# A change to a kernel

A Trainium2 kernel in raw Bass for eight cores. Each change is traced through the code before it is run; then its result is given, and at the end why.

## The inputs

From the reference program:

~~~python
kernel_name = 'mk_recurrent_d1_jaxref_1024_2ee045'
def setup_inputs(seed: int = 0):
    np.random.seed(seed)
    _w = jnp.asarray
    def _L0_attn_setup():
        import jax, jax.numpy as jnp
        import numpy as np
        import math
        H = 16
        N_EMBD = 1024
        EPS = 1e-05
        key = jax.random.key(seed)
        ks = jax.random.split(key, 6)
        B, T, C = (2, 2048, 1024)
        x = jax.random.normal(ks[0], (B, T, C), dtype=jnp.float32)
        s = 0.02
        Wq = jax.random.normal(ks[1], (C, N_EMBD), dtype=jnp.float32) * s
        Wk = jax.random.normal(ks[2], (C, N_EMBD), dtype=jnp.float32) * s
        Wv = jax.random.normal(ks[3], (C, N_EMBD), dtype=jnp.float32) * s
        Wo = jax.random.normal(ks[4], (N_EMBD, C), dtype=jnp.float32) * s
        return {'x': x, 'Wq': Wq, 'bq': jnp.zeros((N_EMBD,), jnp.float32), 'Wk': Wk, 'bk': jnp.zeros((N_EMBD,), jnp.float32), 'Wv': Wv, 'bv': jnp.zeros((N_EMBD,), jnp.float32), 'Wo': Wo, 'bo': jnp.zeros((C,), jnp.float32), 'gamma': jnp.ones((C,), jnp.float32), 'beta': jnp.zeros((C,), jnp.float32)}
    _L0_attn_in = _L0_attn_setup()
    def _L0_ffn_setup():
        import jax, jax.numpy as jnp
        import numpy as np
        DIM = 1024
        HIDDEN = 3072
        SCALE = 1.0 / 127.0
        def _dequant(w_int, dtype):
            return w_int.astype(dtype) * jnp.asarray(SCALE, dtype)
        key = jax.random.key(seed)
        k_x, k_g, k_u, k_d = jax.random.split(key, 4)
        x = jax.random.normal(k_x, (4, 2048, DIM), dtype=jnp.float32)
        w_gate = jax.random.randint(k_g, (HIDDEN, DIM), -127, 128, dtype=jnp.int32)
        w_up = jax.random.randint(k_u, (HIDDEN, DIM), -127, 128, dtype=jnp.int32)
        w_down = jax.random.randint(k_d, (DIM, HIDDEN), -127, 128, dtype=jnp.int32)
        return {'x': x, 'w_gate': w_gate, 'w_up': w_up, 'w_down': w_down}
    _L0_ffn_in = _L0_ffn_setup()
    _d = {
        "L0_attn_x": _L0_attn_in["x"],
        "L0_attn_Wq": _L0_attn_in["Wq"],
        "L0_attn_bq": _L0_attn_in["bq"],
        "L0_attn_Wk": _L0_attn_in["Wk"],
        "L0_attn_bk": _L0_attn_in["bk"],
        "L0_attn_Wv": _L0_attn_in["Wv"],
        "L0_attn_bv": _L0_attn_in["bv"],
        "L0_attn_Wo": _L0_attn_in["Wo"],
        "L0_attn_bo": _L0_attn_in["bo"],
        "L0_attn_gamma": _L0_attn_in["gamma"],
        "L0_attn_beta": _L0_attn_in["beta"],
        "L0_ffn_w_gate": _L0_ffn_in["w_gate"],
        "L0_ffn_w_up": _L0_ffn_in["w_up"],
        "L0_ffn_w_down": _L0_ffn_in["w_down"],
    }
    _x0 = _d["L0_attn_x"]
    _d["L0_attn_x"] = jax.random.normal(jax.random.fold_in(jax.random.key(seed), 1), (16, 2048, 1024), dtype=_x0.dtype)
    del _x0
    return _d
~~~

## The kernel

This version passes the check below. Parts that the changes do not touch are left out, as marked.

~~~python
import numpy as np
import ml_dtypes
from contextlib import ExitStack
import concourse.bass as bass
import concourse.mybir as mybir
from concourse.bass_utils import run_bass_kernel_spmd
F32 = mybir.dt.float32
BF16 = mybir.dt.bfloat16
I32 = mybir.dt.int32
AF = mybir.ActivationFunctionType
AL = mybir.AluOpType
AX = mybir.AxisListType
NB = 2
T = 2048
D = 1024
HID = 3072
NHC = 24
NHG = 8
def A(t, off, dims):
    return bass.AP(t, off, [list(d) for d in dims])
def build_program():
    nc = bass.Bass("TRN2", target_bir_lowering=False)
    x_in = nc.dram_tensor("x", [NB, T, D], F32, kind="ExternalInput")
# ... lines 24 to 31 stand in the diff
    heads_in = nc.dram_tensor("heads", [128, 128], BF16, kind="ExternalInput")
    pick_in = nc.dram_tensor("pick", [128, 2], F32, kind="ExternalInput")
    idf_in = nc.dram_tensor("identf", [128, 128], F32, kind="ExternalInput")
    y_out = nc.dram_tensor("y", [NB, T, D], F32, kind="ExternalOutput")
    scr_gu = nc.dram_tensor("scr_gu", [NHC, 128, 2048], BF16)
    scr_wd = nc.dram_tensor("scr_wd", [NHC // 2, 128, 2048], BF16)
    scr_wo = nc.dram_tensor("scr_wo", [2, 128, 8, D], BF16)
    scr_o = nc.dram_tensor("scr_o", [2, NB, D, T], BF16)
    ctx = ExitStack()
    def SB(n, s, d):
        return ctx.enter_context(nc.sbuf_tensor(n, s, d))
    def PS(n, s, d):
        return ctx.enter_context(nc.psum_tensor(n, s, d))
    def sem(n):
        return ctx.enter_context(nc.semaphore(n))
    MEM = SB("mem", [128, 204 * 256], F32)
    tri_s = SB("tri_s", [128, 128], F32)
    idf_s = SB("idf_s", [128, 128], F32)
    one_f = SB("one_f", [128, 128], F32)
# ... lines 51 to 57 stand in the diff
        o = int(kb * 256)
        return MEM[:, o:o + n]
    def b16(kb, n):
        o = int(kb * 256)
        return MEM[:, o:o + n // 2].bitcast(BF16)
    XN = b16(0, 16 * T)
    xn4 = XN.rearrange("p (h dc t) -> p h dc t", h=2, dc=8)
    def xn(part, dc, lo, n):
        o = (part * 8 + dc) * T + lo
        return XN[:, o:o + n]
    xt = [f32(128 + 4 * i, 1024) for i in range(3)]
    xnt = [f32(140 + 4 * i, 1024) for i in range(2)]
    st6 = [tiny[:, 0:12], tiny[:, 12:24]]
    mv = [tiny[:, 24:26], tiny[:, 26:28]]
    lnv = [tiny[:, 28:29], tiny[:, 29:30]]
    rs = [tiny[:, 30:31], tiny[:, 31:32]]
# ... lines 74 to 93 stand in the diff
    PK = tiny[:, 54:56]
    NEGM = [tiny[:, 56:58], tiny[:, 58:60]]
    AVB, SUMB, PJ = pb[4], pb[5], [pb[6], pb[7]]
# ... lines 97 to 102 left out
    vecs = [gamb, betb, bob]
# ... lines 104 to 114 left out
    wgu = [b16(184, 2048), b16(188, 2048), b16(152, 2048), b16(156, 2048)]
    wdt = [b16(192, 2048), b16(196, 2048)]
    ld_const = sem("ld_const")
    v_const = sem("v_const")
    ld_x = [sem("ld_x%d" % i) for i in range(3)]
    v_bn = sem("v_bn")
    v_mv = sem("v_mv")
    a_ln = sem("a_ln")
    a_rs = sem("a_rs")
    v_xn = sem("v_xn")
# ... lines 125 to 138 stand in the diff
    t_n = sem("t_n")
    v_rd = sem("v_rd")
    v_x = sem("v_x")
    t_x = sem("t_x")
# ... lines 143 to 149 stand in the diff
    t_av = sem("t_av")
    a_fl = sem("a_fl")
# ... lines 152 to 158 stand in the diff
    ld_ot = [sem("ld_ot0"), sem("ld_ot1")]
    t_op = sem("t_op")
    v_oe = sem("v_oe")
# ... lines 162 to 181 left out
    STEPS = [(qb, a) for qb in range(4) for a in range(0, 4 * qb + 4, 2)]
    ND = len(STEPS)
    PER_B = ND * NHG
    def tiles(d):
        qb, a = STEPS[d]
        out = []
        for st in (a, a + 1):
            lo = max(qb * 512, st * 128)
            for hh in range(2):
                out.append((st, hh, lo, qb * 512 + 512 - lo))
        return out
    def diag(d):
        qb, a = STEPS[d]
        return a >= 4 * qb
    def fill(pair, b, first):
# ... lines 197 to 202 left out
        if vload:
            seq += [(0, ("W", "v", vset, 0)), (0, ("W", "v", vset, 1))]
# ... lines 205 to 207 left out
        elif k < 6:
            groups += [("v", vset, 4 * (k % 2) + i) for i in range(4)]
        n = 0
        for gi, g in enumerate(groups):
            total = 48 if g[0] == "v" else 24
            cost = 0.5 if g[0] == "v" else 1.0
            for m in range(total):
                seq.append((cost, ("F", g, m, m + 1, m + 1 == total)))
                if m == total // 2 and 1 <= gi <= 8:
                    seq.append((0, ("N", pair, gi - 1)))
                if m == total // 2 and gi == 9:
                    seq.append((0, ("X", pair)))
            if gi == 3 and pair + 1 < NHG:
                seq.append((0, ("W", "k", pair + 1, 0)))
            if gi == 7:
                if pair + 1 < NHG:
                    seq.append((0, ("W", "q", pair + 1, 0)))
        if len(groups) == 8:
            seq += [(1e-3, ("N", pair, 7)), (1e-3, ("X", pair))]
        return seq
    def joined(events):
        out = []
        for e in events:
            if e[0] == "F" and out and out[-1][0] == "F" and out[-1][1] == e[1] and out[-1][3] == e[2]:
                out[-1] = ("F", e[1], out[-1][2], e[3], e[4])
            else:
                out.append(e)
        return out
    def attention_order(b):
# ... lines 237 to 242 stand in the diff
        def flush():
# ... lines 244 to 254 stand in the diff
                seq = [(0, ("W", "o", k, 0))] + seq
            mm = [s for s in seq if s[0] != 1e-3]
            tail = [s[1] for s in seq if s[0] == 1e-3]
# ... lines 258 to 269 stand in the diff
                    spent += mm[at][0]
# ... lines 271 to 287 stand in the diff
    NW = [len(w) for w in WITEMS]
    def w_source(e):
        if e[1] == "o":
            return A(wo_in, e[2] * D, [[8 * D, 128], [1, D]])
        if e[1] == "v":
            return A(wv_in, (e[2] * 2 + e[3]) * 131072, [[1024, 128], [1, 1024]])
        return A(wqk_in, ({"q": 0, "k": 1}[e[1]] * NHG + e[2]) * 131072, [[1024, 128], [1, 1024]])
    kq_done, v_done = [], []
    g = 0
    for b in range(NB):
        at = {}
        for e in ORDER[b]:
            if e[0] == "F" and e[4]:
                g += 1
                at[e[1]] = g
        kq_done.append([at[("q", k, 3)] for k in range(NHG)])
        v_done.append([at[("v", k // 2, 7)] for k in range(NHG)])
    LASTD = [max(d for d in range(ND) if STEPS[d][0] == qb) for qb in range(4)]
    DIAGS = sum(diag(d) for d in range(ND))
    def mk_done(J):
        return 4 * (J // ND * DIAGS + sum(diag(d) for d in range(J % ND)))
    with nc.Block() as block:
        @block.sync
        def _(e):
            for dst, src in ((tri_s, tri_in), (heads_s, heads_in), (pick_s, pick_in),
                             (idf_s, idf_in), (bqk_s, bqk_in)):
                e.dma_start(out=dst[:, :], in_=src[:, :]).then_inc(ld_const, 16)
            iw = 0
            for b in range(NB):
                if b:
                    e.wait_ge(v_o2, b * 16)
# ... lines 319 to 325 stand in the diff
                    if tt >= 3:
# ... lines 327 to 357 stand in the diff
                    if ev[0] == "E2":
                        k, qb = ev[1], ev[2]
# ... lines 360 to 366 stand in the diff
                e.wait_ge(st_o[0], (b + 1) * 16 * 32)
                e.wait_ge(st_o[1], (b + 1) * 16 * 32)
                e.wait_ge(t_av, (b + 1) * PER_B)
                e.wait_ge(st_wo, 8 * 32)
                for i in range(3):
                    e.dma_start(out=vecs[i], in_=A(vec_in, i * D, [[0, 128], [1, D]])).then_inc(ld_vec, 16)
                for p in range(2):
                    e.dma_start(out=wosl[p], in_=A(scr_wo, p * D * D,
                                                   [[8 * D, 128], [1, 8 * D]])).then_inc(ld_wo, 16)
                for tt in range(16):
# ... lines 377 to 379 left out
                    for p in range(2):
                        e.dma_start(out=ofm[p][s].rearrange("p (dc j) -> p dc j", dc=8),
                                    in_=A(scr_o, (p * NB + b) * D * T + tt * 128,
                                          [[T, 128], [128 * T, 8], [1, 128]])).then_inc(ld_ot[s], 16)
                e.wait_ge(v_s, (b + 1) * 16)
                if b == 0:
                    e.wait_ge(cast_w, 16 * 9)
                for tb in range(8):
                    for hc in range(NHC):
# ... lines 389 to 392 left out
                        e.dma_start(out=wgu[s], in_=A(scr_gu, hc * 128 * 2048,
                                                      [[2048, 128], [1, 2048]])).then_inc(ld_gu[s], 16)
                    for h2 in range(NHC // 2):
# ... lines 396 to 399 left out
                        elif n >= 2:
                            e.wait_ge(t_dl, (b * 8 + tb) * 4)
                        e.dma_start(out=wdt[s], in_=A(scr_wd, h2 * 128 * 2048,
                                                      [[2048, 128], [1, 2048]])).then_inc(ld_wd[s], 16)
                    for s in range(2):
                        tt = tb * 2 + s
                        n = b * 16 + tt
                        if n >= 2:
                            e.wait_ge(v_o2, n - 1)
                        e.dma_start(out=xt2[s], in_=A(x_in, (b * T + tt * 128) * D,
# ... lines 410 to 466 stand in the diff
            e.wait_ge(v_const, 4)
            r = 0
            nn = 0
            J = 0
            q = 0
            iw = 0
            need_rd = [0, 0]
            need_neg = [0, 0]
            w_at = {"k": 0, "q": 0, "v": 0, "o": 0}
            for b in range(NB):
                for tt in range(16):
                    n = b * 16 + tt
                    e.wait_ge(v_xn, n + 1)
                    for g in range(2):
# ... lines 481 to 485 left out
                        for j in range(4):
                            dc = g * 4 + j
                            ins = e.transpose(pb[m % 6][:, j * 128:(j + 1) * 128],
# ... lines 489 to 491 left out
                for ev in ORDER[b]:
                    if ev[0] == "W":
                        iw += 1
                        w_at[ev[1]] = iw
                    elif ev[0] == "F":
# ... lines 497 to 505 stand in the diff
                            half, mm = divmod(m, 24)
                            wp, xp = ((0, 0), (0, 1), (1, 0))[mm // 8]
                            dc = mm % 8
                            if kind == "v":
                                ins = e.matmul(bank[:, half * 256:half * 256 + 256],
                                               xn(xp, dc, (2 * i + half) * 128, 128),
                                               WS["v"][wp][:, dc * 256:dc * 256 + 256],
                                               start=(mm == 0), stop=(mm == 23))
                            else:
                                ins = e.matmul(bank[:, 0:512], WS[kind][wp][:, dc * 128:dc * 128 + 128],
                                               xn(xp, dc, i * 512, 512), start=(mm == 0), stop=(mm == 23))
                        if last:
                            ins.then_inc(t_pj, 1)
                            r += 1
# ... lines 520 to 525 stand in the diff
                        need_rd[x] = nn
# ... lines 527 to 533 stand in the diff
                        need_neg[x] = nx
                    elif ev[0] == "S":
                        _, k, d = ev
                        (K0, K1), (Q0, Q1) = KQ[k % 2]
                        if d == 0:
                            e.wait_ge(v_pl, kq_done[b][k])
                        for t0 in (0, 2):
                            if J:
                                e.wait_ge(a_ex, 4 * (J - 1) + t0 + 2)
                            for i, (kx, qx) in enumerate(((K0, Q0), (K0, Q1), (K1, Q0))):
                                for t in (t0, t0 + 1):
                                    st, hh, lo, N = tiles(d)[t]
                                    rr = slice(hh * 64, hh * 64 + 64)
                                    ins = e.matmul(pb[t][:, 0:N], kx[rr, st * 128:st * 128 + 128],
                                                   qx[rr, lo:lo + N], start=(i == 0), stop=(i == 2),
                                                   tile_position=(hh * 64, 0))
                                    if i == 2:
                                        ins.then_inc(t_sc, 1)
                        J += 1
                    elif ev[0] == "AV":
                        _, k, d = ev
                        ja = b * PER_B + k * ND + d
                        qb, a = STEPS[d]
                        Vh, Vl = V[(k // 2) % 2]
                        last = d + 1 == ND or STEPS[d + 1][0] != qb
                        if a == 0:
# ... lines 560 to 562 left out
                            e.wait_ge(v_pl, v_done[b][k])
                        for t0 in (0, 2):
                            e.wait_ge(v_pp, 4 * ja + t0 + 2)
                            for i in range(5):
                                for t in (t0, t0 + 1):
                                    st, hh, lo, N = tiles(d)[t]
# ... lines 569 to 578 left out
                        ins.then_inc(t_av, 1)
# ... lines 580 to 599 left out
                for tb in range(8):
                    t0 = tb * 256
                    for hc in range(NHC):
# ... lines 603 to 605 left out
                        for gu in range(2):
# ... lines 607 to 613 left out
                            for xp in range(2):
                                for dc in range(8):
                                    ins = e.matmul(pb[2 * gu + s][:, 0:256],
                                                   wgu[n % 4][:, (gu * 8 + dc) * 128:(gu * 8 + dc + 1) * 128],
                                                   xn(xp, dc, t0, 256), start=(xp == 0 and dc == 0),
# ... lines 619 to 623 left out
                    for hc in range(NHC):
# ... lines 625 to 628 left out
                        for t2 in range(2):
                            for oh in range(2):
                                for p in range(2):
                                    ins = e.matmul(pb[t2 * 2 + oh][:, 0:512],
# ... lines 633 to 641 left out
        def _(e):
            e.wait_ge(v_const, 4)
            J = 0
# ... lines 645 to 650 stand in the diff
                        n = b * 16 + i
                        e.wait_ge(v_mv, n + 1)
                        if n >= 2:
                            e.wait_ge(v_xn, n - 1)
                        e.activation(lnv[n % 2], mv[n % 2][:, 1:2], AF.Ln, bias=EPS).then_inc(a_ln, 1)
                        e.wait_ge(a_ln, n + 1)
                        e.activation(rs[n % 2], lnv[n % 2], AF.Exp, scale=-0.5).then_inc(a_rs, 1)
                    if i >= 2:
                        tt = i - 2
                        for g in range(2):
                            m = tt * 2 + g
                            e.wait_ge(t_tr, b * 32 + m + 1)
                            e.activation(xn4[:, 0, g * 4:g * 4 + 4, tt * 128:(tt + 1) * 128],
# ... lines 664 to 702 stand in the diff
                        e.wait_ge(t_av, b * PER_B + ev[1] * ND + LASTD[ev[2]] + 1)
                        if q:
                            e.wait_ge(a_li, q)
# ... lines 706 to 709 left out
                        e.activation(LI[q % 2], LN, AF.Exp, scale=-1.0).then_inc(a_li, 1)
                        q += 1
                    elif ev[0] == "E2":
                        n = b * 32 + ev[1] * 4 + ev[2]
# ... lines 714 to 720 stand in the diff
                    if b or tt:
                        e.wait_ge(a_sqc, b * 16 + tt)
                    e.activation(sqc, s_tile(tt), AF.Square,
# ... lines 724 to 727 left out
                e.activation(rc16, rc16, AF.Exp, scale=-0.5).then_inc(a_rsc, 1)
                e.wait_ge(v_s, (b + 1) * 16)
                e.wait_ge(t_op, (b + 1) * 32)
                for tb in range(8):
                    for hc in range(NHC):
# ... lines 733 to 737 left out
                        e.activation(sil[s], pb[s][:, 0:256], AF.Silu, scale=1.0 / 127.0).then_inc(a_sil, 1)
# ... lines 739 to 741 left out
                        e.activation(hact[0][:, hc * 256:(hc + 1) * 256], hfl[s], AF.Copy).then_inc(a_hh, 1)
                    for t2 in range(2):
                        tt = tb * 2 + t2
                        n = b * 16 + tt
                        for h in range(2):
# ... lines 747 to 749 left out
                            e.activation(gt[:, h * 512:(h + 1) * 512], pb[t2 * 2 + h][:, 0:512], AF.Silu,
                                         scale=1.0 / 127.0).then_inc(a_g, 1)
                        e.wait_ge(v_o2, n + 1)
                        e.dma_start(out=A(y_out, (b * T + tt * 128) * D, [[D, 128], [1, D]]),
# ... lines 754 to 757 left out
        def _(e):
# ... lines 759 to 761 left out
            e.memset(NEGM[0], 0.0).then_inc(v_const, 1)
            e.wait_ge(ld_const, 80)
            J = 0
# ... lines 765 to 770 stand in the diff
                    if i < 16:
                        n = b * 16 + i
                        e.wait_ge(ld_x[n % 3], 16 * (n // 3 + 1))
                        for g in range(2):
                            if n >= 2:
                                e.wait_ge(v_mv, n - 1)
                            e.bn_stats(st6[n % 2][:, 6 * g:6 * g + 6],
                                       xt[n % 3][:, g * 512:(g + 1) * 512]).then_inc(v_bn, 1)
# ... lines 779 to 782 left out
                    if 1 <= i <= 16:
# ... lines 784 to 787 left out
                        e.tensor_scalar(xnt[n % 2], xt[n % 3], mv[n % 2][:, 0:1], rs[n % 2],
                                        AL.subtract, AL.mult).then_inc(v_xn, 1)
                    if i >= 2:
                        tt = i - 2
                        for g in range(2):
                            m = tt * 2 + g
                            e.wait_ge(a_hi, b * 32 + m + 1)
# ... lines 795 to 826 stand in the diff
                        x = (r - 1) % 2
                        e.wait_ge(t_n, nn + 1)
                        nx = b * NHG + pair
                        if i == 0 and nx:
                            e.wait_ge(v_x, 4 * nx)
                        e.reduce_max(KM[0][:, i:i + 1], PJ[x][:, 0:512], axis=AX.X).then_inc(v_rd, 1)
                        nn += 1
                        if i == 7:
                            e.wait_ge(v_rd, nn)
                            if nx:
                                e.wait_ge(t_x, nx)
                            e.reduce_max(MX, KM[0].rearrange("p (w c) -> p w c", w=2), axis=AX.X).then_inc(v_x, 1)
# ... lines 839 to 845 stand in the diff
                        nx = b * NHG + ev[1]
                        x = (r - 1) % 2
                        e.wait_ge(t_x, nx + 1)
                        if nx >= 2:
                            e.wait_ge(a_ex, 4 * ND * (nx - 1))
# ... lines 851 to 879 stand in the diff
                    e.wait_ge(t_op, b * 32 + n + 1)
                    e.tensor_add(s_tile(tt)[:, oh * 512:(oh + 1) * 512], pb[n % 4][:, 0:512],
                                 bob[:, oh * 512:(oh + 1) * 512]).then_inc(v_oe, 1)
                e.wait_ge(v_oe, 32 * (b + 1))
                for tt in range(16):
                    e.reduce_sum(suc[:, tt:tt + 1], s_tile(tt), axis=AX.X).then_inc(v_sumc, 1)
# ... lines 886 to 891 left out
                e.scalar_tensor_tensor(m2c, ssqc, 1.0 / 1024.0, m2c, AL.mult, AL.subtract).then_inc(v_stc, 1)
# ... lines 893 to 895 left out
                for tt in range(16):
                    a = s_tile(tt)
                    e.tensor_scalar(a, a, negmuc[:, tt:tt + 1], rc16[:, tt:tt + 1],
                                    AL.add, AL.mult).then_inc(v_n2, 1)
# ... lines 900 to 904 left out
                for tb in range(8):
                    for hc in range(NHC):
# ... lines 907 to 913 left out
                        e.scalar_tensor_tensor(hfl[s], pb[2 + s][:, 0:256], 1.0 / 127.0, sil[s],
                                               AL.mult, AL.mult).then_inc(v_h, 1)
# ... lines 916 to 936 left out
def kernel(L0_attn_x, L0_attn_Wq, L0_attn_bq, L0_attn_Wk, L0_attn_bk,
           L0_attn_Wv, L0_attn_bv, L0_attn_Wo, L0_attn_bo,
           L0_attn_gamma, L0_attn_beta,
           L0_ffn_w_gate, L0_ffn_w_up, L0_ffn_w_down):
    f32 = np.float32
    x = np.ascontiguousarray(np.asarray(L0_attn_x, dtype=f32))
    tri = np.triu(np.ones((128, 128), dtype=f32))
    heads = np.zeros((128, 128), dtype=f32)
    heads[0:64, 0:64] = 1.0
    heads[64:128, 64:128] = 1.0
    pick = np.zeros((128, 2), dtype=f32)
    pick[0, 0] = 1.0
    pick[64, 1] = 1.0
    def by_pair(w):
        return np.asarray(w, dtype=f32).reshape(8, 128, NHG, 128).transpose(2, 1, 0, 3)
    wqk = np.ascontiguousarray(np.stack([by_pair(w) for w in (L0_attn_Wq, L0_attn_Wk)]))
# ... lines 953 to 962 stand in the diff
    wgu = np.ascontiguousarray(np.stack([by_chunk(L0_ffn_w_gate), by_chunk(L0_ffn_w_up)], axis=2)
# ... lines 964 to 970 stand in the diff
        m = dict(base)
        m["x"] = np.ascontiguousarray(x[2 * c:2 * c + 2])
        in_maps.append(m)
    nc = _get_nc()
    res = run_bass_kernel_spmd(nc, in_maps, core_ids=list(range(8)))
    out = np.concatenate([r["y"].reshape(2, T, D) for r in res.results], axis=0)
    return out.astype(np.float32)
~~~

## The check

Each version is built for the chip and then run in the instruction-level simulator with its race detector on. The run must end, and the outputs must be finite and agree with the reference within bounds. A version can fail by a data race, a semaphore race, a deadlock, NaN or inf, wrong values, a read of memory that it has not written, or a refusal by the build. The simulator fills memory that was never written with NaN and refuses most reads of bytes that still belong to an earlier tile.

## Change 1, to the kernel above

~~~diff
--- before.py
+++ after.py
@@ -24,8 +24,8 @@
     wqk_in = nc.dram_tensor("wqk", [2, NHG, 128, 8, 128], F32, kind="ExternalInput")
     wv_in = nc.dram_tensor("wv", [NHG // 2, 2, 128, 4, 256], F32, kind="ExternalInput")
     wo_in = nc.dram_tensor("wo", [128, 8, D], F32, kind="ExternalInput")
-    bqk_in = nc.dram_tensor("bqk", [128, 16], F32, kind="ExternalInput")
-    vec_in = nc.dram_tensor("vecs", [4, D], F32, kind="ExternalInput")
+    bqk_in = nc.dram_tensor("bqkv", [128, 24], F32, kind="ExternalInput")
+    vec_in = nc.dram_tensor("vecs", [3, D], F32, kind="ExternalInput")
     wgu_in = nc.dram_tensor("wgu", [NHC, 128, 2 * 8 * 128], I32, kind="ExternalInput")
     wd_in = nc.dram_tensor("wd", [NHC // 2, 128, 2 * D], I32, kind="ExternalInput")
     tri_in = nc.dram_tensor("tri", [128, 128], F32, kind="ExternalInput")
@@ -51,7 +51,7 @@
     heads_s = SB("heads_s", [128, 128], BF16)
     one_b = SB("one_b", [128, 64], BF16)
     pick_s = SB("pick_s", [128, 2], F32)
-    bqk_s = SB("bqk_s", [128, 16], F32)
+    bqk_s = SB("bqk_s", [128, 24], F32)
     tiny = SB("tiny", [128, 64], F32)
     pb = [PS("pb%d" % i, [128, 512], F32) for i in range(8)]
     def f32(kb, n):
@@ -74,20 +74,18 @@
     EPS = tiny[:, 32:33]
     KQ = [[[b16(64 + 16 * s + 8 * w + 4 * p, T) for p in range(2)] for w in range(2)] for s in range(2)]
     V = [[b16(96 + 16 * s + 8 * p, 4096) for p in range(2)] for s in range(2)]
-    PT = [f32(128 + 2 * i, 512) for i in range(4)]
+    PT = [[f32(128 + 2 * i, 512) for i in range(4)], [f32(kb, 512) for kb in (176, 178, 196, 198)]]
     PH = [[b16(136 + 4 * s + i, 512) for i in range(4)] for s in range(2)]
     PL = [[b16(144 + 4 * s + i, 512) for i in range(4)] for s in range(2)]
     WS = {"k": [b16(152, 1024), b16(154, 1024)], "q": [b16(156, 1024), b16(158, 1024)],
           "v": [b16(160, 2048), b16(164, 2048)], "o": [b16(200, 1024), b16(202, 1024)]}
     WST = [f32(168, 1024), f32(172, 1024)]
-    EV = [f32(176, 512), f32(178, 512)]
     SQ = [b16(180, 512), b16(181, 512)]
     LN = f32(182, 512)
     LI = [f32(184, 512), f32(186, 512)]
     O32 = [f32(188, 512), f32(190, 512)]
     OH = [b16(192, 512), b16(193, 512)]
     OL = [b16(194, 512), b16(195, 512)]
-    BV = f32(196, 1024)
     KM = [tiny[:, 34:42], tiny[:, 42:50]]
     MX = tiny[:, 50:52]
     COL = tiny[:, 52:53]
@@ -125,14 +123,12 @@
     t_tr = sem("t_tr")
     a_hi = sem("a_hi")
     v_lo = sem("v_lo")
-    ld_bv = sem("ld_bv")
     cast_w = sem("cast_w")
     ld_w = [sem("ld_w0"), sem("ld_w1")]
-    p_wh = sem("p_wh")
-    p_w = sem("p_w")
+    a_wh = sem("a_wh")
+    v_w = sem("v_w")
     st_wo = sem("st_wo")
     t_pj = sem("t_pj")
-    v_pe = sem("v_pe")
     a_sq = sem("a_sq")
     a_ev = sem("a_ev")
     v_pl = sem("v_pl")
@@ -143,7 +139,7 @@
     v_neg = sem("v_neg")
     t_sc = sem("t_sc")
     a_ex = sem("a_ex")
-    p_mk = sem("p_mk")
+    v_mk = sem("v_mk")
     a_ph = sem("a_ph")
     v_ph = sem("v_ph")
     v_pp = sem("v_pp")
@@ -152,7 +148,7 @@
     a_li = sem("a_li")
     v_ml = sem("v_ml")
     a_oh = sem("a_oh")
-    p_ol = sem("p_ol")
+    v_ol = sem("v_ol")
     st_o = [sem("st_o0"), sem("st_o1")]
     ld_vec = sem("ld_vec")
     ld_wo = sem("ld_wo")
@@ -237,6 +233,8 @@
         ev = []
         late = []
         def put(e):
+            if e[0] == "F" and e[4]:
+                flush()
             ev.append(e)
             if e[0] == "F" and e[4]:
                 late.append(("G", e[1]))
@@ -244,11 +242,12 @@
             ev.extend(late)
             late.clear()
         for e in joined([e for _, e in fill(0, b, True)]):
-            if e[0] == "F" and e[4] and len(late):
+            if e[0] in "NX":
                 flush()
             put(e)
         flush()
         ev.append(("S", 0, 0))
+        ends = []
         for k in range(NHG):
             seq = fill(k + 1, b, False) if k + 1 < NHG else []
             if b == 0:
@@ -258,12 +257,13 @@
             total = sum(c for c, _ in mm)
             at = 0
             spent = 0.0
-            last = ND - 4
+            last = ND - 5 if tail else ND - 4
             for d in range(ND):
                 j = k * ND + d + 1
                 if j < PER_B:
                     ev.append(("S", j // ND, j % ND))
-                    flush()
+                ev.extend(ends)
+                ends.clear()
                 part = []
                 goal = total * (d + 1) / (last + 1)
                 while at < len(mm) and (spent < goal - 1e-9 or d >= last):
@@ -271,17 +271,17 @@
                     part.append(mm[at][1])
                     at += 1
                 for e in joined(part):
-                    if e[0] == "N":
+                    if e[0] in "NX":
                         flush()
                     put(e)
-                if tail and d >= ND - 3:
-                    flush()
+                flush()
+                if tail and d in (ND - 4, ND - 2):
                     ev.append(tail.pop(0))
                 ev.append(("AV", k, d))
                 if d + 1 == ND or STEPS[d + 1][0] != STEPS[d][0]:
                     ev.append(("E", k, STEPS[d][0]))
-                    late.append(("E2", k, STEPS[d][0]))
-        flush()
+                    ends.append(("E2", k, STEPS[d][0]))
+        ev.extend(ends)
         return ev
     ORDER = [attention_order(b) for b in range(NB)]
     WITEMS = [[e for e in ORDER[b] if e[0] == "W"] for b in range(NB)]
@@ -319,7 +319,6 @@
                     e.wait_ge(t_dl, b * 32)
                     e.wait_ge(st_y[0], 128 * b)
                     e.wait_ge(st_y[1], 128 * b)
-                e.dma_start(out=BV, in_=A(vec_in, 3 * D, [[0, 128], [1, D]])).then_inc(ld_bv, 16)
                 nload = 0
                 for tt in range(16):
                     n = b * 16 + tt
@@ -327,31 +326,22 @@
                         e.wait_ge(v_xn, n - 2)
                     e.dma_start(out=xt[n % 3], in_=A(x_in, (b * T + tt * 128) * D,
                                                      [[D, 128], [1, D]])).then_inc(ld_x[n % 3], 16)
-                    if tt >= 2 and nload < 6:
-                        if iw >= 2:
-                            e.wait_ge(p_w, iw - 1)
+                    if tt in (2, 3):
                         e.dma_start(out=WST[iw % 2], in_=w_source(WITEMS[b][nload])).then_inc(ld_w[iw % 2], 16)
                         iw += 1
                         nload += 1
-                        if nload == 4:
-                            break
-                for tt in range(tt + 1, 16):
-                    n = b * 16 + tt
-                    e.wait_ge(v_xn, n - 2)
-                    e.dma_start(out=xt[n % 3], in_=A(x_in, (b * T + tt * 128) * D,
-                                                     [[D, 128], [1, D]])).then_inc(ld_x[n % 3], 16)
                 q = b * 32
                 wo_n = 0
                 for ev in ORDER[b]:
                     if ev[0] == "W":
                         ahead = 2 + WITEMS[b].index(ev)
                     if ev[0] == "W" and nload < NW[b] and nload <= ahead:
-                        e.wait_ge(p_w, iw - 1)
+                        e.wait_ge(v_w, iw - 1)
                         e.dma_start(out=WST[iw % 2], in_=w_source(WITEMS[b][nload])).then_inc(ld_w[iw % 2], 16)
                         iw += 1
                         nload += 1
                     if ev[0] == "W" and ev[1] == "o":
-                        e.wait_ge(p_w, sum(NW[:b]) + WITEMS[b].index(ev) + 1)
+                        e.wait_ge(v_w, sum(NW[:b]) + WITEMS[b].index(ev) + 1)
                         for p in range(2):
                             e.dma_start(out=A(scr_wo, p * D * D + ev[2] * D, [[8 * D, 128], [1, D]]),
                                         in_=WS["o"][p]).then_inc(st_wo, 16)
@@ -360,7 +350,7 @@
                         e.wait_ge(a_oh, q + 1)
                         e.dma_start(out=A(scr_o, (b * D + k * 128) * T + qb * 512, [[T, 128], [1, 512]]),
                                     in_=OH[q % 2]).then_inc(st_o[q % 2], 16)
-                        e.wait_ge(p_ol, q + 1)
+                        e.wait_ge(v_ol, q + 1)
                         e.dma_start(out=A(scr_o, ((NB + b) * D + k * 128) * T + qb * 512, [[T, 128], [1, 512]]),
                                     in_=OL[q % 2]).then_inc(st_o[q % 2], 16)
                         q += 1
@@ -410,57 +400,20 @@
                                                       [[D, 128], [1, D]])).then_inc(ld_x2[s], 16)
         @block.gpsimd
         def _(e):
-            iw = 0
-            q = 0
-            J = 0
-            mk = 0
-            wo_n = 0
             ncast = 0
-            pj = 0
-            e.wait_ge(ld_const, 80)
-            for b in range(NB):
-                for ev in ORDER[b]:
-                    if ev[0] == "W":
-                        hi, lo = WS[ev[1]]
-                        if ev[1] == "v":
-                            hi, lo = [t[:, ev[3] * 1024:ev[3] * 1024 + 1024] for t in (hi, lo)]
-                        e.wait_ge(ld_w[iw % 2], 16 * (iw // 2 + 1))
-                        if ev[1] == "o":
-                            e.wait_ge(st_wo, 32 * wo_n)
-                            wo_n += 1
-                        else:
-                            e.wait_ge(t_pj, pj)
-                        e.tensor_copy(hi, WST[iw % 2]).then_inc(p_wh, 1)
-                        e.wait_ge(p_wh, iw + 1)
-                        e.tensor_sub(lo, WST[iw % 2], hi).then_inc(p_w, 1)
-                        iw += 1
-                    elif ev[0] == "F" and ev[4]:
-                        pj += 1
-                    elif ev[0] == "S":
-                        d = ev[2]
-                        if diag(d):
-                            for t in range(4):
-                                e.wait_ge(a_ex, 4 * J + t + 1)
-                                e.tensor_tensor(PT[t][:, 0:128], PT[t][:, 0:128], tri_s[:, :],
-                                                AL.mult).then_inc(p_mk, 1)
-                        if b == 0 and d == 4 and ncast < 9:
-                            for _ in range(2 if ncast < 8 else 1):
-                                i = ncast
-                                if i < 6:
-                                    e.dma_start(out=A(scr_gu, i * 4 * 262144, [[2048, 512], [1, 2048]]),
-                                                in_=A(wgu_in, i * 4 * 262144, [[2048, 512], [1, 2048]])).then_inc(cast_w, 16)
-                                else:
-                                    i -= 6
-                                    e.dma_start(out=A(scr_wd, i * 4 * 262144, [[2048, 512], [1, 2048]]),
-                                                in_=A(wd_in, i * 4 * 262144, [[2048, 512], [1, 2048]])).then_inc(cast_w, 16)
-                                ncast += 1
-                        J += 1
-                    elif ev[0] == "E2":
-                        e.wait_ge(a_oh, q + 1)
-                        if q >= 2:
-                            e.wait_ge(st_o[q % 2], 32 * (q // 2))
-                        e.tensor_sub(OL[q % 2], O32[q % 2], OH[q % 2]).then_inc(p_ol, 1)
-                        q += 1
+            for ev in ORDER[0]:
+                if ev[0] == "S" and ev[2] == 4:
+                    e.wait_ge(a_ex, 4 * (ev[1] * ND + ev[2]) + 4)
+                    for _ in range(2 if ncast < 8 else 1):
+                        i = ncast
+                        if i < 6:
+                            e.dma_start(out=A(scr_gu, i * 4 * 262144, [[2048, 512], [1, 2048]]),
+                                        in_=A(wgu_in, i * 4 * 262144, [[2048, 512], [1, 2048]])).then_inc(cast_w, 16)
+                        elif i < 9:
+                            i -= 6
+                            e.dma_start(out=A(scr_wd, i * 4 * 262144, [[2048, 512], [1, 2048]]),
+                                        in_=A(wd_in, i * 4 * 262144, [[2048, 512], [1, 2048]])).then_inc(cast_w, 16)
+                        ncast += 1
         @block.tensor
         def _(e):
             e.wait_ge(ld_const, 80)
@@ -497,9 +450,10 @@
                         _, (kind, idx, i), m0, m1, last = ev
                         bank = PJ[r % 2]
                         if m0 == 0:
-                            e.wait_ge(p_w, w_at[kind])
+                            e.wait_ge(v_w, w_at[kind])
                             if r >= 2:
-                                e.wait_ge(v_pe, r - 1)
+                                e.wait_ge(a_ev, r - 1)
+                                e.wait_ge(v_pl, r - 1)
                             e.wait_ge(v_rd, need_rd[r % 2])
                             e.wait_ge(v_neg, need_neg[r % 2])
                         for m in range(m0, m1):
@@ -520,6 +474,8 @@
                     elif ev[0] == "N":
                         x = (r - 1) % 2
                         e.wait_ge(a_sq, nn + 1)
+                        e.wait_ge(a_ev, r)
+                        e.wait_ge(v_pl, r)
                         e.matmul(PJ[x][:, 0:512], heads_s[:, :], SQ[nn % 2],
                                  start=True, stop=True).then_inc(t_n, 1)
                         nn += 1
@@ -527,7 +483,8 @@
                     elif ev[0] == "X":
                         x = (r - 1) % 2
                         e.wait_ge(v_rd, nn)
-                        e.wait_ge(v_pe, r)
+                        e.wait_ge(a_ev, r)
+                        e.wait_ge(v_pl, r)
                         nx = b * NHG + ev[1] + 1
                         e.wait_ge(v_x, 4 * nx)
                         e.matmul(PJ[x][:, 0:2], one_f[:, :], PK, start=True, stop=True).then_inc(t_x, 1)
@@ -645,6 +602,9 @@
             q = 0
             r = 0
             nn = 0
+            iw = 0
+            wo_n = 0
+            e.wait_ge(ld_const, 80)
             for b in range(NB):
                 for i in range(18):
                     if i < 16:
@@ -664,39 +624,55 @@
                                          pb[m % 6][:, 0:512].rearrange("p (dc j) -> p dc j", dc=4),
                                          AF.Copy).then_inc(a_hi, 1)
                 for ev in ORDER[b]:
-                    if ev[0] == "F" and ev[4]:
+                    if ev[0] == "W":
+                        hi = WS[ev[1]][0]
+                        if ev[1] == "v":
+                            hi = hi[:, ev[3] * 1024:ev[3] * 1024 + 1024]
+                        e.wait_ge(ld_w[iw % 2], 16 * (iw // 2 + 1))
+                        if ev[1] == "o":
+                            e.wait_ge(st_wo, 32 * wo_n)
+                            wo_n += 1
+                        else:
+                            e.wait_ge(t_pj, r)
+                        e.activation(hi, WST[iw % 2], AF.Copy).then_inc(a_wh, 1)
+                        iw += 1
+                    elif ev[0] == "F" and ev[4]:
                         kind, idx, i = ev[1]
-                        e.wait_ge(v_pe, r + 1)
+                        e.wait_ge(t_pj, r + 1)
                         if kind == "v":
-                            dst = V[idx % 2][0][:, i * 512:(i + 1) * 512]
+                            e.activation(V[idx % 2][0][:, i * 512:(i + 1) * 512], PJ[r % 2][:, 0:512],
+                                         AF.Copy).then_inc(a_ev, 1)
                         else:
-                            dst = KQ[idx % 2]["kq".index(kind)][0][:, i * 512:(i + 1) * 512]
+                            c = (8 if kind == "k" else 0) + idx
+                            e.activation(KQ[idx % 2]["kq".index(kind)][0][:, i * 512:(i + 1) * 512],
+                                         PJ[r % 2][:, 0:512], AF.Identity,
+                                         bias=bqk_s[:, c:c + 1]).then_inc(a_ev, 1)
                             if nn >= 2:
                                 e.wait_ge(t_n, nn - 1)
-                            e.activation(SQ[nn % 2], EV[r % 2], AF.Square).then_inc(a_sq, 1)
+                            e.activation(SQ[nn % 2], PJ[r % 2][:, 0:512], AF.Square,
+                                         bias=bqk_s[:, c:c + 1]).then_inc(a_sq, 1)
                             nn += 1
-                        e.activation(dst, EV[r % 2], AF.Copy).then_inc(a_ev, 1)
                         r += 1
                     elif ev[0] == "S":
                         _, k, d = ev
                         if d == 0:
                             e.wait_ge(v_neg, b * NHG + k + 1)
+                        if J >= 2:
+                            e.wait_ge(t_av, J - 1)
+                            e.wait_ge(v_pp, 4 * (J - 1))
                         for t in range(4):
                             st, hh, lo, N = tiles(d)[t]
                             e.wait_ge(t_sc, 4 * J + t + 1)
-                            if J:
-                                e.wait_ge(v_pp, 4 * (J - 1) + t + 1)
-                            e.activation(PT[t][:, 0:N], pb[t][:, 0:N], AF.Exp,
-                                         bias=NEGM[k % 2][:, hh:hh + 1]).then_inc(a_ex, 1)
-                            if t % 2:
-                                N0 = tiles(d)[t - 1][3]
+                            e.activation(PT[J % 2][t][:, 0:N], pb[t][:, 0:N], AF.Exp,
+                                         bias=NEGM[k % 2][:, hh:hh + 1], scale=0.125).then_inc(a_ex, 1)
+                            if t >= 2:
+                                t1 = 2 * (t - 2)
+                                N1 = tiles(d)[t1][3]
                                 if diag(d):
-                                    e.wait_ge(p_mk, mk_done(J) + t)
+                                    e.wait_ge(v_mk, mk_done(J) + t1 + 1)
                                 else:
-                                    e.wait_ge(a_ex, 4 * J + t)
-                                if J >= 2:
-                                    e.wait_ge(t_av, J - 1)
-                                e.activation(PH[J % 2][t - 1][:, 0:N0], PT[t - 1][:, 0:N0],
+                                    e.wait_ge(a_ex, 4 * J + t1 + 1)
+                                e.activation(PH[J % 2][t1][:, 0:N1], PT[J % 2][t1][:, 0:N1],
                                              AF.Copy).then_inc(a_ph, 1)
                         J += 1
                     elif ev[0] == "E":
@@ -714,7 +690,8 @@
                         e.wait_ge(v_ml, n + 1)
                         if n >= 2:
                             e.wait_ge(st_o[n % 2], 32 * (n // 2))
-                        e.activation(OH[n % 2], O32[n % 2], AF.Copy).then_inc(a_oh, 1)
+                        e.activation(OH[n % 2], O32[n % 2], AF.Identity,
+                                     bias=bqk_s[:, 16 + ev[1]:17 + ev[1]]).then_inc(a_oh, 1)
                 e.wait_ge(ld_vec, 48 * (b + 1))
                 for tt in range(16):
                     e.wait_ge(v_oe, b * 32 + 2 * tt + 2)
@@ -765,6 +742,9 @@
             q = 0
             r = 0
             rl = 0
+            iw = 0
+            qo = 0
+            nk = 0
             nn = 0
             for b in range(NB):
                 for i in range(18):
@@ -795,32 +775,29 @@
                             e.tensor_sub(xn4[:, 1, g * 4:g * 4 + 4, tt * 128:(tt + 1) * 128],
                                          pb[m % 6][:, 0:512].rearrange("p (dc j) -> p dc j", dc=4),
                                          xn4[:, 0, g * 4:g * 4 + 4, tt * 128:(tt + 1) * 128]).then_inc(v_lo, 1)
-                e.wait_ge(ld_bv, 16 * (b + 1))
                 for ev in ORDER[b]:
-                    if ev[0] == "F" and ev[4]:
-                        kind, idx, i = ev[1]
-                        e.wait_ge(t_pj, r + 1)
-                        if r >= 2:
-                            e.wait_ge(a_ev, r - 1)
-                            e.wait_ge(v_pl, r - 1)
-                        if kind == "v":
-                            bv = BV[:, idx * 256:idx * 256 + 256].unsqueeze(1).broadcast_to([128, 2, 256])
-                            e.tensor_tensor(EV[r % 2].rearrange("p (h j) -> p h j", h=2),
-                                            PJ[r % 2][:, 0:512].rearrange("p (h j) -> p h j", h=2),
-                                            bv, AL.add).then_inc(v_pe, 1)
-                        else:
-                            c = (8 if kind == "k" else 0) + idx
-                            e.tensor_scalar(EV[r % 2], PJ[r % 2][:, 0:512], bqk_s[:, c:c + 1],
-                                            0.5 if kind == "k" else 0.25, AL.add, AL.mult).then_inc(v_pe, 1)
+                    if ev[0] == "W":
+                        hi, lo = WS[ev[1]]
+                        if ev[1] == "v":
+                            hi, lo = [t[:, ev[3] * 1024:ev[3] * 1024 + 1024] for t in (hi, lo)]
+                        e.wait_ge(a_wh, iw + 1)
+                        e.tensor_sub(lo, WST[iw % 2], hi).then_inc(v_w, 1)
+                        iw += 1
+                    elif ev[0] == "F" and ev[4]:
                         r += 1
                     elif ev[0] == "G":
                         kind, idx, i = ev[1]
+                        e.wait_ge(a_ev, rl + 1)
                         if kind == "v":
                             hi, lo = [V[idx % 2][p][:, i * 512:(i + 1) * 512] for p in range(2)]
+                            e.tensor_sub(lo, PJ[rl % 2][:, 0:512], hi).then_inc(v_pl, 1)
                         else:
+                            c = (8 if kind == "k" else 0) + idx
                             hi, lo = [KQ[idx % 2]["kq".index(kind)][p][:, i * 512:(i + 1) * 512] for p in range(2)]
-                        e.wait_ge(a_ev, rl + 1)
-                        e.tensor_sub(lo, EV[rl % 2], hi).then_inc(v_pl, 1)
+                            nk += 1
+                            e.wait_ge(a_sq, nk)
+                            e.scalar_tensor_tensor(lo, PJ[rl % 2][:, 0:512], bqk_s[:, c:c + 1], hi,
+                                                   AL.add, AL.subtract).then_inc(v_pl, 1)
                         rl += 1
                     elif ev[0] == "N":
                         _, pair, i = ev
@@ -839,7 +816,7 @@
                             e.wait_ge(v_x, 4 * nx + 1)
                             e.tensor_add(COL, MX[:, 0:1], MX[:, 1:2]).then_inc(v_x, 1)
                             e.wait_ge(v_x, 4 * nx + 2)
-                            e.tensor_scalar(COL, COL, -0.505, -0.01, AL.mult, AL.add).then_inc(v_x, 1)
+                            e.tensor_scalar(COL, COL, -0.505 / 8.0, -0.01, AL.mult, AL.add).then_inc(v_x, 1)
                             e.wait_ge(v_x, 4 * nx + 3)
                             e.tensor_scalar(PK, pick_s[:, :], COL, None, AL.mult).then_inc(v_x, 1)
                     elif ev[0] == "X":
@@ -851,29 +828,40 @@
                         e.tensor_copy(NEGM[ev[1] % 2], PJ[x][:, 0:2]).then_inc(v_neg, 1)
                     elif ev[0] == "S":
                         d = ev[2]
-                        for t in range(4):
-                            if t % 2 == 0:
-                                t1 = t + 1
-                                N1 = tiles(d)[t1][3]
-                                if diag(d):
-                                    e.wait_ge(p_mk, mk_done(J) + t1 + 1)
-                                e.wait_ge(a_ex, 4 * J + t1 + 1)
-                                if J >= 2:
-                                    e.wait_ge(t_av, J - 1)
-                                e.tensor_copy(PH[J % 2][t1][:, 0:N1], PT[t1][:, 0:N1]).then_inc(v_ph, 1)
-                                e.wait_ge(a_ph, 2 * J + t // 2 + 1)
-                            else:
-                                e.wait_ge(v_ph, 2 * J + t // 2 + 1)
+                        for t0 in (0, 2):
+                            if diag(d):
+                                for t in (t0, t0 + 1):
+                                    e.wait_ge(a_ex, 4 * J + t + 1)
+                                    e.tensor_tensor(PT[J % 2][t][:, 0:128], PT[J % 2][t][:, 0:128], tri_s[:, :],
+                                                    AL.mult).then_inc(v_mk, 1)
+                                e.wait_ge(v_mk, mk_done(J) + t0 + 2)
+                            t = t0 + 1
                             N = tiles(d)[t][3]
-                            e.tensor_sub(PL[J % 2][t][:, 0:N], PT[t][:, 0:N],
+                            e.wait_ge(a_ex, 4 * J + t + 1)
+                            if J >= 2 and t0 == 0:
+                                e.wait_ge(t_av, J - 1)
+                            e.tensor_copy(PH[J % 2][t][:, 0:N], PT[J % 2][t][:, 0:N]).then_inc(v_ph, 1)
+                            e.wait_ge(v_ph, 2 * J + t0 // 2 + 1)
+                            e.tensor_sub(PL[J % 2][t][:, 0:N], PT[J % 2][t][:, 0:N],
+                                         PH[J % 2][t][:, 0:N]).then_inc(v_pp, 1)
+                            t = t0
+                            e.wait_ge(a_ph, 2 * J + t0 // 2 + 1)
+                            e.tensor_sub(PL[J % 2][t][:, 0:N], PT[J % 2][t][:, 0:N],
                                          PH[J % 2][t][:, 0:N]).then_inc(v_pp, 1)
                         J += 1
                     elif ev[0] == "E":
                         e.wait_ge(a_li, q + 1)
                         if q >= 2:
-                            e.wait_ge(p_ol, q - 1)
+                            e.wait_ge(v_ol, q - 1)
                         e.tensor_mul(O32[q % 2], AVB[:, 0:512], LI[q % 2]).then_inc(v_ml, 1)
                         q += 1
+                    elif ev[0] == "E2":
+                        e.wait_ge(a_oh, qo + 1)
+                        if qo >= 2:
+                            e.wait_ge(st_o[qo % 2], 32 * (qo // 2))
+                        e.scalar_tensor_tensor(OL[qo % 2], O32[qo % 2], bqk_s[:, 16 + ev[1]:17 + ev[1]], OH[qo % 2],
+                                               AL.add, AL.subtract).then_inc(v_ol, 1)
+                        qo += 1
                 e.wait_ge(ld_vec, 48 * (b + 1))
                 for n in range(32):
                     tt, oh = n // 2, n % 2
@@ -953,10 +941,10 @@
     wv = np.asarray(L0_attn_Wv, dtype=f32).reshape(2, 4, 128, NHG // 2, 256).transpose(3, 0, 2, 1, 4)
     wv = np.ascontiguousarray(wv)
     wo = np.ascontiguousarray(np.asarray(L0_attn_Wo, dtype=f32).reshape(8, 128, D).transpose(1, 0, 2))
-    bqk = np.ascontiguousarray(np.concatenate(
-        [np.asarray(v, dtype=f32).reshape(8, 128).T for v in (L0_attn_bq, L0_attn_bk)], axis=1))
+    bqkv = np.ascontiguousarray(np.concatenate(
+        [np.asarray(v, dtype=f32).reshape(8, 128).T for v in (L0_attn_bq, L0_attn_bk, L0_attn_bv)], axis=1))
     vecs = np.ascontiguousarray(np.stack(
-        [np.asarray(v, dtype=f32) for v in (L0_attn_gamma, L0_attn_beta, L0_attn_bo, L0_attn_bv)]))
+        [np.asarray(v, dtype=f32) for v in (L0_attn_gamma, L0_attn_beta, L0_attn_bo)]))
     def by_chunk(w):
         w = np.asarray(w, dtype=np.int32).reshape(NHC, 128, 8, 128)
         return w.transpose(0, 3, 2, 1)
@@ -964,7 +952,7 @@
                                ).reshape(NHC, 128, 2048)
     wd = np.asarray(L0_ffn_w_down, dtype=np.int32).T.reshape(NHC // 2, 2, 128, D)
     wd = np.ascontiguousarray(wd.transpose(0, 2, 1, 3)).reshape(NHC // 2, 128, 2 * D)
-    base = dict(wqk=wqk, wv=wv, wo=wo, bqk=bqk, vecs=vecs, wgu=wgu, wd=wd, tri=tri,
+    base = dict(wqk=wqk, wv=wv, wo=wo, bqkv=bqkv, vecs=vecs, wgu=wgu, wd=wd, tri=tri,
                 heads=heads.astype(ml_dtypes.bfloat16), pick=pick, identf=np.eye(128, dtype=f32))
     in_maps = []
     for c in range(8):
~~~

### Trace

1. Hunks in order.
- Inputs: `bqkv` [128,24], `vecs` [3,D]; `bqk_s` gains 32 B per partition.
- Memory: `PT` becomes two sets (128–136 KiB and 176, 178, 196, 198); `EV` and `BV` disappear.
- Semaphores: `p_wh/p_w/p_mk/p_ol` become `a_wh/v_w/v_mk/v_ol`; `v_pe` and `ld_bv` go.
- `attention_order`: `G` is flushed before the next finished `F` and before `N`/`X`; `E2` goes to `ends`; tail steps move to d = ND-4 and ND-2.
- sync: two weight preloads, waits on `v_w` and `v_ol`.
- gpsimd: only casting DMAs remain.
- tensor: `F`, `N`, `X` wait on `a_ev` and `v_pl`.
- scalar: weight hi copies, evacuation of `PJ`, `Exp` with scale 0.125, new `PH` order, bias on `OH`.
- vector: weight lo, `G` from PSUM, masks, `E2`, a new `COL` factor.
- Host: the names follow.

2. Does it fit? `MEM` is 204*256*4 = 208896 B. tri, idf and one_f take 1536; heads 256; one_b 128; pick 8; bqk 96; tiny 256. The sum is 211176 B. The Trainium skill's SBUF page gives about 208 KiB usable, so about 1,600 B remain.

3. New `PT[1]` addresses. 176–180 held `EV`, 196–200 held `BV`; between them sit SQ 180–182, LN 182–184, LI to 188, O32 to 192, OH/OL to 196. WS "o" starts at 200. No overlap inside attention. `wdt[1]` is 196–200: its load follows `e.wait_ge(t_av, (b+1)*PER_B)` and `v_s`. Each AV waits `v_pp`, and `v_pp` follows `a_ph`, so every `PT` read is over. In b=1 the first `Exp` waits `t_sc`, which the in-order PE gives after the FFN matmuls.

4. Weights. Could sync, scalar and vector lock? Items 0 and 1 load at tt 2 and 3. At W index 0, iw=2: sync waits `v_w`>=1, then loads item 2 into WST[0]. `v_w` 1 follows `a_wh` 1, so both readers of slot 0 are finished. At index 1 it waits 2 and loads item 3. In general index i needs item i finished, and that item was loaded at index i-2. For b=1 the preload has no `v_w` wait, but `e.wait_ge(v_o2, b * 16)` is a vector increment after all b=0 W work. The `ld_w` counts per parity are 16, 32, ..., one load in flight per semaphore, so no mixed count.
Overwriting WS: scalar waits `t_pj, r`, and "o" waits `st_wo, 32 * wo_n`; vector's lo waits `a_wh`. A partial group open at a W event uses another kind (k after group 3, q after group 7). The "v" insertion point is partly in unseen lines, but it leads the seq.

5. Projection banks. Group r goes to `PJ[r%2]`. Scalar waits `t_pj` r+1, writes hi (`a_ev`), and for k/q reads the bank again for `SQ` (`a_sq`). Vector's `G` waits `a_ev` rl+1 and, for k/q, `a_sq` nk; nk counts exactly the k/q groups. So scalar and vector never read one bank together, which the PSUM page would call a collision. Group r+2 waits `a_ev` and `v_pl` at r+1, which cover the Square because `v_pl` followed `a_sq`.
`N` writes bank (r-1)%2 after `a_sq`, `a_ev` r, `v_pl` r. Is `G` of that group before `N` on vector? `if e[0] in "NX": flush()` puts it there. `reduce_max` then reads, and the next user of the bank waits `need_rd`.

6. Could the delayed `G` deadlock? PE group r needs `v_pl` r-1, that is `G` of r-2; `put` flushes it before the last `F` of r-1. Vector's `F` only counts. First trip: groups 0, 1 free; group 2 needs `G`(0), placed before F-last(1). Middle, with a tail: fill ends at d=15 (ND=20), `flush()`, `N` at d=16 with r at that pair's eighth group, `X` at d=18, then S(k+1,0) at d=19, where scalar waits `v_neg`. Last, k=7: no fill, one W "o" at d=16. `SQ` reuse waits `t_n, nn - 1`, whose `N` lies one group earlier in order.
`kq_done` and `v_done` count `v_pl`; flush precedes every AV, so those waits have producers.

7. Softmax loop. J=0: exps 0, 1, 2, then `PH[0][0]` once `v_mk`>=1. Vector masks t=0 after `a_ex` 1 and t=1 after 2, copies and subtracts t=1, then waits `a_ph` 1. Exp 3 follows without needing vector's second half; `t1`=2 waits `v_mk` 3, which needs `a_ex` 3 and, through vector's first half, `a_ph` 1, both given before it. No cycle. J=2 reuses PT[0]: `v_pp`>=4 says J=0's subtractions are done, `t_av`>=1 says AV(0) read PH and PL. AV(0) stands before S(2) in PE order. Vector repeats the `t_av` wait at `t0 == 0`. The last J=319 waits `t_av` 318 and `v_pp` 1272, of the 1280 in total. AV waits 4*ja+t0+2; vector emits t0+1 then t0, so both are covered, and `mk_done` counts four per diagonal step, as emitted.

8. `E2`. Order is AV, E, S, E2. The E multiply waits `a_li`; `E2` on scalar waits `v_ml`; vector waits `a_oh` and `st_o` 32*(qo//2). Could OH(q)'s 16 stand in for an old store? OH(q) was written only after the same `st_o` wait on scalar, so the older 32 had landed. O32 reuse waits `v_ol, q - 1`, and `E2`(q-2) is earlier on vector. `ev.extend(ends)` closes the last head. Whether AV at a==0 waits for AVB's reader is in lines left out, and unchanged.

9. gpsimd: at d==4 of heads 0–3 two casts, head 4 one; from head 5 i>=9 issues nothing. Nine DMAs meet `cast_w` 16*9.

10. Values. Old scales 0.5*0.25 = 0.125 now sit in `Exp`. The shift bound is (kk+qq)/16, and -0.505/8 is just over it. Entries of q have deviation near 0.64, squared norms near 26; even 60 each gives a shift near -7.6, with no underflow. The v bias is added after division by the row sum, valid as weights sum to one; column 16+k matches the pair's 128 channels. `(PJ+b)-hi` mirrors `Identity` with the same bias.

11. Operands: `scalar_tensor_tensor` has one PSUM input and SBUF bf16 output; SBUF inputs begin at partition 0. Scalar now reads `bqk_s` after `e.wait_ge(ld_const, 80)`. `bqkv` matches the dram name and the map key; vec rows 0–2 exist.

12. Weighing: nothing found fails. The wait for finished `xn` before the first `F` lies in unseen lines and is untouched. The riskiest new access is vector's late read of `PJ[rl % 2]`, held by `e.wait_ge(a_sq, nk)` and, against the PE, by `e.wait_ge(v_pl, r - 1)`. The forecast is a pass, with residual risk in unseen lines.

Verdict before the run: it passes the check (chance of passing: 84 in 100).

### Result

The version passed the check. It also gave the right result on a Trainium2 chip.

## Why change 1 passed

A near version failed with a data race:

~~~text
PsumBankConflict: PSUM bank conflict (core 0): DVE READ(pb6) and the earlier Activation READ(pb6) both use PSUM bank 6, partitions 0-31, and nothing orders them: the earlier instruction is Activation instruction #70 and engine DVE is only synchronized with Activation instructions through #69.
Prior Instruction I-40706 : ACT Activation out=[dt.bfloat16@mem_set+92160:[[104448, 128], [1, 512]]] in=[dt.float32@pb6_set:[[512, 128], [1, 512]], dt.float32@bqk_s_set+8:[[24, 128], [1, 1]], 1, 0] func=ActivationFunctionType.Square  update:S[a_sq]++1
[cut]
~~~

From that version to this one:

~~~diff
--- before.py
+++ after.py
@@ -243,5 +243,5 @@
             late.clear()
         for e in joined([e for _, e in fill(0, b, True)]):
-            if e[0] == "N":
+            if e[0] in "NX":
                 flush()
             put(e)
@@ -272,5 +272,5 @@
                     at += 1
                 for e in joined(part):
-                    if e[0] == "N":
+                    if e[0] in "NX":
                         flush()
                     put(e)
@@ -745,4 +745,5 @@
             iw = 0
             qo = 0
+            nk = 0
             nn = 0
             for b in range(NB):
@@ -794,4 +795,6 @@
                             c = (8 if kind == "k" else 0) + idx
                             hi, lo = [KQ[idx % 2]["kq".index(kind)][p][:, i * 512:(i + 1) * 512] for p in range(2)]
+                            nk += 1
+                            e.wait_ge(a_sq, nk)
                             e.scalar_tensor_tensor(lo, PJ[rl % 2][:, 0:512], bqk_s[:, c:c + 1], hi,
                                                    AL.add, AL.subtract).then_inc(v_pl, 1)
~~~

The place that broke in the near version was the late read of a projection bank. For a k or q group, scalar reads `PJ[r % 2]` twice: the `AF.Identity` that gives `a_ev`, then the `AF.Square` that gives `a_sq`. Vector's `G` then reads the same bank in `e.scalar_tensor_tensor(lo, PJ[rl % 2][:, 0:512], ...`. Waiting `a_ev, rl + 1` covers only the first of the two.

The near version had that wait alone. Its message names a DVE read and an Activation read of pb6, with DVE "only synchronized with Activation instructions through #69" while the prior instruction, #70, is a Square updating `a_sq`. Instruction #69 is likely the Identity. Of the lines that differ, `nk += 1` and `e.wait_ge(a_sq, nk)` order vector after the Square. The `"NX"` lines concern another order that this message does not report: the PE's `X` waits `v_pl, r` while vector's `X` waits `t_x`, so a `G` left behind `X` would leave each waiting for the other. `nk` starts at 0 before the loop over `b` and rises once per k or q group, as `a_sq` does, so the counts agree. A v group has one scalar read and needs only `a_ev`.

The rule comes from the message, and the Trainium skill's PSUM page agrees: two engines may not touch one bank and quadrant together, two reads included. The wait also lets `v_pl` stand for the Square when the PE waits `v_pl, r - 1` before refilling the bank.

The trace in hindsight. The forecast was right. Step 5 decided it: it saw both scalar reads and closed them with `a_sq`, the order whose absence the near version's run reports. Step 6 is false in one place: "Last, k=7: no fill, one W "o" at d=16" holds for batch 0 alone, since that item is added under `if b == 0:`; in batch 1 the list for k=7 is empty. The conclusion stands. Step 4 allows for a partial group open at a W event, but none arises: the printed `W` items stand between groups, outside the loop over `m`. Step 4's place for the "v" load, step 8's wait for AVB's reader and step 12's wait for finished `xn` rested on left-out lines. The simulator pass settles those orders for the checker; the separate chip run shows a right result there.

To carry over. When an evacuation is split so that two engines read one PSUM bank directly, check that the later engine waits for the other engine's last read of the bank, not its first, and that the counter skips groups without the extra read.
